# A change to a kernel

A Trainium2 kernel in raw Bass for eight cores. Each change is traced through the code before it is run; then its result is given, and at the end why.

## The inputs

From the reference program:

~~~python
kernel_name = 'mk_macaron_d1_jaxref_1024_a3c2a1'
def setup_inputs(seed: int = 0):
    np.random.seed(seed)
    _w = jnp.asarray
    def _L0_attn_setup():
        import jax, jax.numpy as jnp
        import numpy as np
        import math
        N_HEADS, D_HEAD, D_MODEL = (16, 64, 1024)
        B, S = (4, 2048)
        NEG_MASK = -100000.0
        key = jax.random.key(seed)
        ks = jax.random.split(key, 9)
        bound = math.sqrt(6.0 / (D_MODEL + D_HEAD))
        def w(k):
            return jax.random.uniform(k, (N_HEADS, D_MODEL, D_HEAD), jnp.float32, -bound, bound)
        return {'x': jax.random.normal(ks[0], (B, S, D_MODEL), jnp.float32), 'Q_w': w(ks[1]), 'Q_b': jnp.zeros((N_HEADS, D_HEAD), jnp.float32), 'K_w': w(ks[2]), 'K_b': jnp.zeros((N_HEADS, D_HEAD), jnp.float32), 'V_w': w(ks[3]), 'V_b': jnp.zeros((N_HEADS, D_HEAD), jnp.float32), 'O_w': jax.random.uniform(ks[4], (N_HEADS, D_HEAD, D_MODEL), jnp.float32, -bound, bound), 'O_b': jnp.zeros((D_MODEL,), jnp.float32)}
    _L0_attn_in = _L0_attn_setup()
    def _L0_ffn_setup():
        import jax, jax.numpy as jnp
        import numpy as np
        D_MODEL, D_FF, RANK = (1024, 4096, 256)
        B, S = (4, 4096)
        key = jax.random.key(seed)
        ks = jax.random.split(key, 7)
        return {'x': jax.random.normal(ks[0], (B, S, D_MODEL), dtype=jnp.float32), 'U1': jax.random.normal(ks[1], (D_MODEL, RANK), dtype=jnp.float32) * 0.02, 'V1': jax.random.normal(ks[2], (RANK, D_FF), dtype=jnp.float32) * 0.02, 'b1': jnp.zeros((D_FF,), dtype=jnp.float32), 'U2': jax.random.normal(ks[3], (D_FF, RANK), dtype=jnp.float32) * 0.02, 'V2': jax.random.normal(ks[4], (RANK, D_MODEL), dtype=jnp.float32) * 0.02, 'b2': jnp.zeros((D_MODEL,), dtype=jnp.float32)}
    _L0_ffn_in = _L0_ffn_setup()
    _d = {
        "L0_attn_x": _L0_attn_in["x"],
        "L0_attn_Q_w": _L0_attn_in["Q_w"],
        "L0_attn_Q_b": _L0_attn_in["Q_b"],
        "L0_attn_K_w": _L0_attn_in["K_w"],
        "L0_attn_K_b": _L0_attn_in["K_b"],
        "L0_attn_V_w": _L0_attn_in["V_w"],
        "L0_attn_V_b": _L0_attn_in["V_b"],
        "L0_attn_O_w": _L0_attn_in["O_w"],
        "L0_attn_O_b": _L0_attn_in["O_b"],
        "L0_ffn_U1": _L0_ffn_in["U1"],
        "L0_ffn_V1": _L0_ffn_in["V1"],
        "L0_ffn_b1": _L0_ffn_in["b1"],
        "L0_ffn_U2": _L0_ffn_in["U2"],
        "L0_ffn_V2": _L0_ffn_in["V2"],
        "L0_ffn_b2": _L0_ffn_in["b2"],
    }
    _x0 = _d["L0_attn_x"]
    _d["L0_attn_x"] = jax.random.normal(jax.random.fold_in(jax.random.key(seed), 1), (8, 2048, 1024), dtype=_x0.dtype)
    del _x0
    return _d
~~~

## The kernel

This version passes the check below. Parts that the changes do not touch are left out, as marked.

~~~python
import numpy as np
import ml_dtypes
import concourse.bass as bass
import concourse.mybir as mybir
from concourse.bass_utils import run_bass_kernel_spmd
F32 = mybir.dt.float32
BF16 = mybir.dt.bfloat16
AF = mybir.ActivationFunctionType
OP = mybir.AluOpType
AX = mybir.AxisListType
S = 2048
D = 1024
NM = D // 128
NP = 8
RK = 256
DF = 4096
NF = DF // 128
TC = 512
NCH = S // TC
EPS = 1e-5
KB = 1024
LAG = 3
C_B1, C_B2, C_QB, C_KB, C_OB, NCOL = 0, 32, 40, 48, 56, 64
class Signal:
    def __init__(self, name, step=1):
        self.name, self.step = name, step
        self.sem, self.n, self.value = None, 0, {}
    def begin(self, nc):
        self.sem, self.n = (nc.alloc_semaphore(self.name) if nc else None), 0
    def mark(self, key):
        self.n += self.step
        self.value[key] = self.n
        return self.sem, self.step
    def at(self, key):
        return self.sem, self.value.get(key, 0)
class Counting:
    def same(self, *args, **kw):
        return self
# ... lines 39 to 41 left out
    def __init__(self, e):
        self.e, self.seen = e, {}
    def wait_ge(self, sem, value):
        if value > self.seen.get(id(sem), 0):
            self.seen[id(sem)] = value
            self.e.wait_ge(sem, value)
def build_nc():
    nc = bass.Bass("TRN2", target_bir_lowering=False, dynamic_dma_scratch_size=2048)
    def dram(name, shape, dt=F32, kind="ExternalInput"):
        return nc.dram_tensor(name, shape, dt, kind=kind).ap()
# ... lines 52 to 70 left out
    def region(size):
        o = pos[0]
        pos[0] += size
        assert pos[0] <= 229344, pos[0]
        return o
    def at(name, shape, dt, off):
        return nc.alloc_sbuf_tensor_at(name, [128] + shape, dt, offset=off)
    R_X, R_YB, R_AT = region(64 * KB), region(32 * KB), region(32 * KB)
    R_V, R_QK, R_PT, R_W = region(24 * KB), region(24 * KB), region(8 * KB), region(16 * KB)
    R_SQ, R_RS, R_VAR = region(8 * KB), region(4 * KB), region(4 * KB)
    R_C = region(5 * KB)
# ... lines 82 to 89 left out
    cols = at("cols", [NCOL], F32, R_C + 2 * KB)
# ... lines 91 to 97 left out
    nmax = small[:, 9:17]
    ucol = small[:, 17:21]
    nbias = small[:, 21:25]
    ps = nc.alloc_psum_tensor("ps", [128, 8, 512], F32)
    u1b = at("u1b", [NM, RK], BF16, R_PT)
    v2b = at("v2b", [2, D], BF16, R_PT + 4 * KB)
    v1b = at("v1b", [8, 2, 512], BF16, R_AT)
    u2b = at("u2b", [NF, RK], BF16, R_AT + 16 * KB)
    NST = 6
    stg = at("stg", [NST, 1024], F32, R_V)
    hb = at("hb", [4, TC], BF16, R_QK)
    pb = at("pb", [2, 2, TC], BF16, R_QK + 4 * KB)
    qm = at("qm", [2, 2, TC], BF16, R_QK + 8 * KB)
    sq1 = at("sq1", [NM, TC], BF16, R_W + 8 * KB)
    V = [at(f"V{i}", [16, 2, 192], BF16, R_V + 12 * KB * i) for i in range(2)]
    QZ = [at(f"QZ{i}", [2, S], BF16, R_QK + 12 * KB * i) for i in range(2)]
    KM = [at(f"KM{i}", [S], BF16, R_QK + 12 * KB * i + 8 * KB) for i in range(2)]
    pt = at("pt", [4, 2, TC], BF16, R_PT)
    wqk = at("wqk", [2, NM, 128], BF16, R_W)
    wvb = at("wvb", [NM, 256], BF16, R_W + 4 * KB)
    wst = at("wst", [2, NM, 128], F32, R_W + 8 * KB)
    nsq_a = at("nsq_a", [4, TC], BF16, R_SQ)
    nsq_b = at("nsq_b", [4, TC], BF16, R_PT)
    LR = [at("LR0", [TC], F32, R_RS + 2 * KB), at("LR1", [TC], F32, R_VAR + 2 * KB)]
    wo = at("wo", [NM, NP, 128], BF16, R_W)
    wos = at("wos", [3, NP, 128], F32, R_V)
    xb3 = [at("xb3a", [NM, TC], BF16, R_QK + 12 * KB), at("xb3b", [NM, TC], BF16, R_V)]
    u1c = at("u1c", [NM, RK], BF16, R_QK + 20 * KB)
    pb2 = at("pb2", [2, 2, TC], BF16, R_V + 8 * KB)
    v1c = at("v1c", [8, 2, 512], BF16, R_YB)
    u2c = at("u2c", [NF, RK], BF16, R_YB + 16 * KB)
    v2c = at("v2c", [2, D], BF16, R_V + 12 * KB)
    qm2 = at("qm2", [2, 2, TC], BF16, R_V + 16 * KB)
    hb2 = at("hb2", [4, TC], BF16, R_PT)
    def flat(ap):
        return ap.rearrange("p a b -> p (a b)")
    def tiles(n, c):
        return (yb[:, c] if n < 3 else xb3[c % 2][:, :, :]), (sq1 if n == 1 and c else sq)
    plan = []
    def do(name, *args):
        plan.append((name,) + args)
    bank_n = [0]
    def main_bank():
        bank_n[0] += 1
        return 6 + bank_n[0] % 2
    def side_bank():
        return 6 + (bank_n[0] + 1) % 2
    def qk_units(p, which, ch, q="dve"):
        b = main_bank()
        for k in range(NM):
            do("qk", p, which, ch, k, b, q)
            yield
    def v_units(gr, kt0):
        b = main_bank()
        for u in range(8):
            do("v", gr, kt0, u, b)
            yield
    def o_units(c, m, b=None):
        b = main_bank() if b is None else b
        for k in range(NP):
            do("o", c, m, k, b)
            yield
    def norm_units(p, which, ch):
        do("norm", p, which, ch, side_bank())
        yield
    def bound_units(p):
        do("bound_out", p, side_bank())
        yield
    def center_units(pieces):
        do("center", tuple(pieces), side_bank())
        yield
        yield
    def qk_pieces(p):
        return [("q", p), ("k", p)]
    def v_pieces(gr):
        return [("v", gr, 0), ("v", gr, 1)]
    def mid(p, main, which):
        for u, _ in enumerate(main, 1):
            yield
            if u == 4:
                for w, ch in which:
                    yield from norm_units(p, w, ch)
    def go(units):
        for _ in units:
            pass
    extra = {}
    def put(c, s, name, *args):
        extra.setdefault(NF * c + s, []).append((name,) + args)
    def ffn_steps(n):
        g_end = NCH * NF
        for g in range(g_end + 2):
            if g < g_end:
                do("v1", n, g)
            for name, *args in extra.pop(g, []):
                if name == "go":
                    go(args[0]())
                else:
                    do(name, *args)
            if g >= 2:
                u = g - 2
                if u % NF == 1:
                    do("u2", n, u - 1)
                if u % NF:
                    do("u2", n, u)
        assert not extra
# ... lines 203 to 220 left out
        for m in range(8):
            put(c, 3 + (3 * m) // 2, "tile", 1, c - 1, m, (7, 5, 6)[m % 3])
            if m % 2:
                put(c, 3 + (3 * m) // 2, "prep", 2, c - 1, m // 2)
        put(c, 17, "stat", 2, c - 1, 7, 5)
        if c + 1 < NCH:
            for i in range(4):
                put(c, 14 + i, "prep", 1, c + 1, i)
            put(c, 20, "stat", 1, c + 1, 6, 7)
        put(c, 23, "break1", c, 5, 6)
        for m in range(8):
            put(c, 26 + (3 * m) // 4, "scale", c - 1, m)
    put(1, 9, "keep")
    put(1, 20, "v_ones", 0)
    put(2, 18, "v_ones", 1)
    put(2, 20, "q_zeros", 1)
    put(3, 1, "load_qk", 0, 0)
    put(3, 1, "load_qk", 0, 1)
    put(3, 1, "load_vb", 0)
    put(3, 1, "load_cf")
    for w in range(2):
        put(3, 6 + w, "cast_qk", 0, w)
    put(3, 14, "go", lambda: center_units(qk_pieces(0)))
    for j in range(2):
        put(3, 14, "load_v", 0, j)
        put(3, 20, "cast_v", 0, j)
    put(3, 22, "go", lambda: center_units(v_pieces(0)))
    for kt in (0, 2):
        put(3, 23, "go", lambda kt=kt: v_units(0, kt))
    for w in range(2):
        put(3, 24, "load_qk", 1, w)
    ffn_steps(1)
    do("q_zeros", 0)
    go(qk_units(0, 0, 0))
    for m in range(NM):
        do("tile", 1, 3, m, (5, 3, 4, 0, 1, 2)[m % 6])
        if m % 2:
            do("prep", 2, 3, m // 2)
    for kt in (4, 6, 8):
        go(v_units(0, kt))
    do("stat", 2, 3, 5, 3)
    do("root2")
    go(qk_units(0, 1, 0, "act"))
    go(mid(0, qk_units(0, 0, 1), [(0, 0)]))
    for m in range(NM):
        do("scale", 3, m)
    go(mid(0, qk_units(0, 1, 1, "act"), [(1, 0)]))
    go(mid(0, qk_units(0, 0, 2), [(0, 1)]))
# ... lines 269 to 276 left out
    ORDER = [(0, 0), (1, 0), (0, 1), (1, 1), (2, 0), (2, 1), (3, 0), (3, 1)]
# ... lines 278 to 283 left out
    NS = len(steps)
    pair_end = {p: max(i for i in range(NS) if steps[i][0] == p) for p in range(NP)}
# ... lines 286 to 293 left out
        def last_norm():
            yield from norms[7]
            do("bound", p + 1)
        side = dict(zip((1, 2, 4, 5, 6, 7, 8) if gr < 4 else (1, 2, 3, 4, 5, 6, 7), norms))
        after = {}
# ... lines 299 to 371 left out
    def pull(upto):
        nonlocal acc
        while acc < upto:
            if next(win, "end") == "end":
                return
            acc += 1
# ... lines 378 to 430 left out
    signals = []
    def signal(name, step=1):
        signals.append(Signal(name, step))
        return signals[-1]
# ... lines 435 to 439 left out
    kept = {n: signal("kept_" + n, 16) for n in ("v1", "u2", "u1", "v2")}
    again = {n: signal("again_" + n, 16) for n in ("v1", "u2", "u1", "v2")}
    stored = signal("stored", 16)
    u1_colsum, mean_mm, square_mm, u1_mm, v1_mm, u2_mm, v2_mm = (signal(n) for n in (
        "u1_colsum", "mean_mm", "square_mm", "u1_mm", "v1_mm", "u2_mm", "v2_mm"))
    center_mm, qk_mm, v_mm, norm_mm, bound_mm, s_mm, av_mm, o_mm = (signal(n) for n in (
        "center_mm", "qk_mm", "v_mm", "norm_mm", "bound_mm", "s_mm", "av_mm", "o_mm"))
    sq_act, mean_sq, root_ln, root, gelu, qm_act, k_act = (signal(n) for n in (
        "sq_act", "mean_sq", "root_ln", "root", "gelu", "qm_act", "k_act"))
    bound_ln, bound_root, exped, den_ln, den_inv = (signal(n) for n in (
        "bound_ln", "bound_root", "exped", "den_ln", "den_inv"))
    u1_cast, u1_ready, v1_cast, v2_cast, b2_half = (signal(n) for n in (
        "u1_cast", "u1_ready", "v1_cast", "v2_cast", "b2_half"))
    xb_dve, sq_dve, var_dve, pb_dve, qm_dve, x_add, y_dve = (signal(n) for n in (
        "xb_dve", "sq_dve", "var_dve", "pb_dve", "qm_dve", "x_add", "y_dve"))
    centered, qk_dve, nsq_dve, nmax_dve, bound_dve, nbias_dve, v_dve, attn_dve, wo_dve, x_attn = (
        signal(n) for n in ("centered", "qk_dve", "nsq_dve", "nmax_dve", "bound_dve", "nbias_dve",
                            "v_dve", "attn_dve", "wo_dve", "x_attn"))
    eps_set, u2_cast, xb_pool, sq_pool, w_cast, ones_set, zeros_set, masked, y_pool = (signal(n) for n in (
        "eps_set", "u2_cast", "xb_pool", "sq_pool", "w_cast", "ones_set", "zeros_set", "masked", "y_pool"))
    def xb_made(n, c, i):
        return (xb_pool if n == 2 and c == NCH - 1 else xb_dve).at((n, c, i))
    def sq_made(n, c, i):
        if (n, c) == (1, 0) or (n, c) == (2, NCH - 1):
            return sq_act.at((n, c, i))
        return (sq_dve if n == 1 else sq_pool).at((n, c, i))
    def y_made(c, m):
        return (y_pool if c == NCH - 1 and m % 2 else y_dve).at((c, m))
    def root_made(n, c):
        if n == 1:
            return root.at((1, c - 1) if c else (1, -1))
        if n == 2:
            return root.at((1, c + 1))
        return root.at((3, c))
    def qk_made(p, which, ch):
        return (k_act if which == 1 and p == 0 else qk_dve).at((p, which, ch))
    def pt_made(i):
        return (masked if steps[i][3] >= steps[i][4] - 2 else exped).at(i)
    def sq_before(n, c):
        if n == 1:
            return (1, c - 1) if c > 1 else None
        if n == 2:
            return (2, c - 1) if c else (1, 0)
        return (3, c - 1) if c else None
    STG = [("u1", 0), ("u1", 1)] + [(k, j) for j in range(8) for k in ("v1", "u2")] + [("v2", 0), ("v2", 1)]
    SLOT = {key: n % NST for n, key in enumerate(STG)}
    STG_CAST = {"u1": u1_ready, "v1": v1_cast, "u2": u2_cast, "v2": v2_cast}
    PIECE = {("q", p): (0, wqk[:, 0]) for p in range(NP)} | {("k", p): (1, wqk[:, 1]) for p in range(NP)} | {
        ("v", gr, j): (j, wvb[:, :, 128 * j:128 * (j + 1)]) for gr in range(4) for j in range(2)}
    FFN = {1: (u1b, v1b, u2b, v2b, hb, pb, qm), 3: (u1c, v1c, u2c, v2c, hb2, pb2, qm2)}
    def tensor(e):
        w = Waiter(e)
        freed = {}
        def bank(b):
            if b in freed:
                sig, key = freed[b]
                w.wait_ge(*sig.at(key))
        def sums(n, c, b, src, sig):
            for k in range(NM):
                if sig is mean_mm:
                    w.wait_ge(*xb_made(n, c, k // 2))
                else:
                    w.wait_ge(*sq_made(n, c, k // 2))
                i = e.matmul(ps[:, b, :], ones, src[:, k, :], start=(k == 0), stop=(k == NM - 1))
            i.then_inc(*sig.mark((n, c)))
        def u1_half(n, c, m, b):
            bank(b)
            if n == 1:
                w.wait_ge(*u1_ready.at(1))
            else:
                w.wait_ge(*again["u1"].at(0))
            u1 = FFN[n][0]
            for k in range(NM):
                i = e.matmul(ps[:, b, :], u1[:, k, 128 * m:128 * (m + 1)], tiles(n, c)[0][:, k, :],
                             start=(k == 0), stop=(k == NM - 1))
            i.then_inc(*u1_mm.mark((n, c, m)))
            freed[b] = pb_dve, (n, c, m)
# ... lines 517 to 522 left out
        def first_sums(i, b, src):
            for k in (2 * i, 2 * i + 1):
                mm = e.matmul(ps[:, b, :], ones, src[:, k, :], start=(k == 0), stop=(k == NM - 1))
            return mm
        for i in range(4):
            w.wait_ge(*xb_dve.at((1, 0, i)))
            mm = first_sums(i, 5, yb[:, 0])
            if i == 3:
                mm.then_inc(*mean_mm.mark((1, 0)))
                w.wait_ge(*sq_act.at((1, 0, i)))
                first_sums(i, 6, sq).then_inc(*square_mm.mark((1, 0)))
            w.wait_ge(*u1_ready.at(1))
            for m in range(2):
# ... lines 536 to 538 left out
                if i == 3:
                    mm.then_inc(*u1_mm.mark((1, 0, m)))
            if i < 3:
                w.wait_ge(*sq_act.at((1, 0, i)))
# ... lines 543 to 545 left out
        for name, *a in plan:
# ... lines 547 to 580 left out
            elif name == "tile":
# ... lines 582 to 591 left out
                e.matmul(ps[:, b, :], v2[:, 1, 128 * m:128 * (m + 1)], qmn[:, c % 2, 1, :],
                         start=False, stop=True).then_inc(*v2_mm.mark((n, c, m)))
                freed[b] = x_add, (n, c, m)
            elif name == "stat":
# ... lines 596 to 623 left out
            elif name == "center":
                pieces, b = a
                for n, key in enumerate(pieces):
                    w.wait_ge(*w_cast.at(key))
                    bank(b)
                    for k in range(NM):
# ... lines 630 to 633 left out
            elif name == "qk":
                p, which, ch, k, b, q = a
                if k == 0:
                    w.wait_ge(*centered.at(("qk"[which], p)))
                    for m in range(NM):
                        w.wait_ge(*y_made(ch, m))
# ... lines 640 to 644 left out
            elif name == "norm":
                p, which, ch, b = a
                w.wait_ge(*nsq_dve.at((p, which, ch)))
                bank(b)
                nsq = nsq_b if p == 0 else nsq_a
                e.matmul(ps[:, b, :], blk2, nsq[:, NSQ[p, which, ch] % 4, :],
                         start=True, stop=True).then_inc(*norm_mm.mark((p, which, ch)))
                freed[b] = nmax_dve, (p, which, ch)
            elif name == "bound_out":
# ... lines 654 to 658 left out
                e.matmul(ps[:, b, 1:2], sel[:, 1, :], ucol[:, 3:4],
                         start=True, stop=True).then_inc(*bound_mm.mark(p))
                freed[b] = nbias_dve, p
            elif name == "v":
                gr, kt0, u, b = a
                if u == 0:
                    w.wait_ge(*centered.at(("v", gr, 1)))
                    for m in range(NM):
                        w.wait_ge(*y_made(kt0 // 4, m))
                    bank(b)
                kt = kt0 + u // 4
                o, t = 256 * (u // 4), 128 * (kt % 4)
                for k in (2 * (u % 4), 2 * (u % 4) + 1):
                    i = e.matmul(ps[:, b, o:o + 256], yb[:, kt // 4, k, t:t + 128], wvb[:, k, :],
                                 start=(k == 0), stop=(k == NM - 1))
                if u == 7:
                    i.then_inc(*v_mm.mark((gr, kt0)))
                    freed[b] = v_dve, (gr, kt0)
            elif name == "s":
                i = a[0]
                p, c, h, r, n, it = steps[i]
                s, sl = (p + 1) % 2, i % 2
                lo = 256 if r == n - 1 else 0
                for which in range(2):
                    for ch in range(4):
                        w.wait_ge(*qk_made(p, which, ch))
                if i >= 2:
                    w.wait_ge(*exped.at(i - 2))
                else:
                    bank(2 * sl)
                    bank(2 * sl + 1)
                for j in range(2):
                    kt = 2 * r + j
                    mm = e.matmul(ps[:, 2 * sl + j, lo:TC], KM[s][:, 128 * kt:128 * (kt + 1)],
                                  QZ[s][:, h, TC * c + lo:TC * (c + 1)], start=True, stop=True)
                mm.then_inc(*s_mm.mark(i))
                freed[2 * sl] = freed[2 * sl + 1] = exped, i
            elif name == "av":
                i = a[0]
                p, c, h, r, n, it = steps[i]
                gr, pr = p // 2, p % 2
                b = 4 + it % 2
                if r == 0:
                    bank(b)
                w.wait_ge(*pt_made(i))
                w.wait_ge(*v_dve.at((gr, 2 * r)))
                w.wait_ge(*ones_set.at(1))
                for j in range(2):
                    kt = 2 * r + j
                    lo = max(0, 128 * (kt - 4 * c))
                    mm = e.matmul(ps[:, b, lo:TC], V[gr % 2][:, kt, pr, 64 * h:64 * h + 128], pt[:, i % 4, j, lo:TC],
                                  start=(kt == 0), stop=(kt == 4 * c + 3), skip_group_check=True)
                mm.then_inc(*av_mm.mark(i))
                freed[b] = attn_dve, (p, c, h)
            elif name == "o":
                c, m, k, b = a
                if k == 0:
                    w.wait_ge(*wo_dve.at(m))
                    bank(b)
                for h in range(2):
                    w.wait_ge(*attn_dve.at((k, c, h)))
                i = e.matmul(ps[:, b, :], wo[:, m, k, :], attn[:, c, k, :], start=(k == 0), stop=(k == NP - 1))
                if k == NP - 1:
                    i.then_inc(*o_mm.mark((c, m)))
                    freed[b] = x_attn, (c, m)
    def scalar(e):
        w = Waiter(e)
        def mean_square(n, c):
            s = 1 if n == 2 else 0
            w.wait_ge(*mean_mm.at((n, c)))
            if n == 2:
                for m in range(NM):
                    w.wait_ge(*y_made(c - 1, m))
            else:
                w.wait_ge(*pb_dve.at((n, c - 1, 1)))
            e.activation(rstd[:, s, :], ps[:, MEAN_BANK[n, c], :], AF.Square).then_inc(*mean_sq.mark((n, c)))
        def inverse(lo, hi, key):
            e.activation(var[:, lo:hi, :], var[:, lo:hi, :], AF.Ln, bias=epsc).then_inc(*root_ln.mark(key))
            w.wait_ge(*root_ln.at(key))
            e.activation(rstd[:, lo:hi, :], var[:, lo:hi, :], AF.Exp, scale=-0.5).then_inc(*root.mark(key))
        w.wait_ge(*eps_set.at(0))
        e.activation(small[:, 25:26], epsc, AF.Ln)
        for i in range(4):
# ... lines 742 to 748 left out
        for name, *a in plan:
            if name == "v1":
# ... lines 751 to 753 left out
                if n == 1 or g >= 4:
                    w.wait_ge(*u2_mm.at((n, g - 4)))
                else:
                    w.wait_ge(*av_mm.at(NS - 1))
                w.wait_ge(*ld_cols.at(0))
                e.activation(FFN[n][4][:, g % 4, :], ps[:, g % 3, :], AF.Gelu_apprx_tanh,
                             bias=cols[:, C_B1 + fc:C_B1 + fc + 1]).then_inc(*gelu.mark((n, g)))
            elif name == "u2":
                n, g = a
                c, fc = divmod(g, NF)
                if fc == NF - 1:
                    w.wait_ge(*u2_mm.at((n, g)))
                    if c >= 2:
                        w.wait_ge(*v2_mm.at((n, c - 2, NM - 1)))
                    elif n == 3:
                        w.wait_ge(*av_mm.at(NS - 1))
# ... lines 770 to 789 left out
                inverse(lo, hi, (1, c))
            elif name == "root2":
                w.wait_ge(*var_dve.at((2, NCH - 1)))
                inverse(1, 2, (1, NCH))
            elif name == "root3":
                w.wait_ge(*var_dve.at((3, 0)))
                inverse(0, 1, (3, 0))
            elif name == "break3":
                c = a[0]
                w.wait_ge(*var_dve.at((3, c + 1)))
                inverse(0, 1, (3, c + 1))
            elif name == "qk":
                p, which, ch, k, b, q = a
                if k == NM - 1 and q == "act":
                    w.wait_ge(*qk_mm.at((p, which, ch)))
                    w.wait_ge(*zeros_set.at((1, 1)))
                    e.activation(KM[1][:, TC * ch:TC * (ch + 1)], ps[:, b, :], AF.Identity,
                                 bias=cols[:, C_KB + p:C_KB + p + 1]).then_inc(*k_act.mark((p, which, ch)))
            elif name == "bound":
                p = a[0]
                w.wait_ge(*bound_dve.at((p, 2)))
                e.activation(ucol[:, 3:4], ucol[:, 2:3], AF.Ln).then_inc(*bound_ln.mark(p))
                w.wait_ge(*bound_ln.at(p))
                e.activation(ucol[:, 3:4], ucol[:, 3:4], AF.Exp, scale=0.5).then_inc(*bound_root.mark(p))
            elif name == "s":
                i = a[0]
                p, c, h, r, n, it = steps[i]
                lo = 256 if r == n - 1 else 0
                w.wait_ge(*s_mm.at(i))
                if i >= 4:
                    w.wait_ge(*av_mm.at(i - 4))
                else:
                    for key in ("v1", "u2", "u1", "v2"):
                        w.wait_ge(*kept[key].at(0))
                w.wait_ge(*nbias_dve.at(p))
                e.activation(pt[:, i % 4, :, lo:TC], ps[:, 2 * (i % 2):2 * (i % 2) + 2, lo:TC], AF.Exp,
                             bias=nbias[:, 2 * (p % 2) + h:2 * (p % 2) + h + 1],
                             scale=0.125).then_inc(*exped.mark(i))
            elif name == "av":
                i = a[0]
                p, c, h, r, n, it = steps[i]
                if r == n - 1:
                    q = it % 2
                    w.wait_ge(*av_mm.at(i))
                    if it >= 2:
                        w.wait_ge(*attn_dve.at(UNIT[it - 2]))
                    else:
                        for m in range(NM):
# ... lines 838 to 840 left out
            elif name == "invert":
                p, c, h, r, n, it = steps[a[0]]
                half = LR[it % 2][64 * h:64 * h + 64, :]
                w.wait_ge(*den_ln.at((p, c, h)))
                e.activation(half, half, AF.Exp, scale=-1.0).then_inc(*den_inv.mark((p, c, h)))
    def vector(e):
        w = Waiter(e)
        def cast_x(n, c, i):
            xb = tiles(n, c)[0]
            e.tensor_copy(xb[:, 2 * i:2 * i + 2, :], x[:, c, 2 * i:2 * i + 2, :]).then_inc(*xb_dve.mark((n, c, i)))
        def variance(n, c):
            s = 1 if n == 2 else 0
            w.wait_ge(*mean_sq.at((n, c)))
            w.wait_ge(*square_mm.at((n, c)))
            e.tensor_tensor(var[:, s, :], ps[:, SQUARE_BANK[n, c], :], rstd[:, s, :],
                            OP.subtract).then_inc(*var_dve.mark((n, c)))
        def scale_p(n, c, m, b):
            w.wait_ge(*u1_mm.at((n, c, m)))
            w.wait_ge(*root_made(n, c))
            if c >= 2:
                w.wait_ge(*v1_mm.at((n, NF * (c - 1) - 1)))
            elif n == 3:
                for j in range(5, 8):
                    w.wait_ge(*wo_dve.at(j))
            e.tensor_tensor(FFN[n][5][:, c % 2, m, :], ps[:, b, :], rstd[:, 0, :],
                            OP.mult).then_inc(*pb_dve.mark((n, c, m)))
        for i in range(2):
            w.wait_ge(*ld_stg[SLOT["u1", i]].at(("u1", i)))
            e.tensor_copy(flat(u1b[:, 4 * i:4 * i + 4, :]), stg[:, i, :]).then_inc(*u1_cast.mark(i))
        w.wait_ge(*ld_x[0][0].at(0))
        cast_x(1, 0, 0)
        w.wait_ge(*u1_colsum.at(0))
        for i in range(2):
            e.tensor_tensor(u1b[:, 4 * i:4 * i + 4, :], stg[:, i, :].rearrange("p (c r) -> p c r", c=4),
                            ps[:, 0:1, 0:RK].broadcast_to([128, 4, RK]),
                            OP.subtract).then_inc(*u1_ready.mark(i))
        for i in range(1, 4):
            w.wait_ge(*ld_x[0][i].at(0))
            cast_x(1, 0, i)
        variance(1, 0)
        def cast_v1(j):
            w.wait_ge(*ld_stg[SLOT["v1", j]].at(("v1", j)))
            e.tensor_copy(flat(v1b[:, j]), stg[:, SLOT["v1", j], :]).then_inc(*v1_cast.mark(j))
        cast_v1(0)
        for m in range(2):
            scale_p(1, 0, m, (7, 3)[m])
        w.wait_ge(*ld_cols.at(0))
        e.tensor_scalar(b2h, cols[:, C_B2:C_B2 + 8], 0.5, None, OP.mult).then_inc(*b2_half.mark(0))
        u1_bank = {}
        for name, *a in plan:
            if name == "u2":
                n, g = a
                c, fc = divmod(g, NF)
                if fc == NF - 1:
                    w.wait_ge(*u2_mm.at((n, g)))
                    if c >= 2:
                        w.wait_ge(*v2_mm.at((n, c - 2, NM - 1)))
                    elif n == 3:
                        w.wait_ge(*av_mm.at(NS - 1))
                    e.tensor_scalar(FFN[n][6][:, c % 2, 0, :], ps[:, 3, :], 0.5, None,
                                    OP.mult).then_inc(*qm_dve.mark((n, c)))
            elif name == "cast_w":
                cast_v1(a[0])
            elif name == "cast_v2":
                for r in range(2):
                    w.wait_ge(*ld_stg[SLOT["v2", r]].at(("v2", r)))
                    e.tensor_copy(v2b[:, r, :], stg[:, SLOT["v2", r], :]).then_inc(*v2_cast.mark(r))
            elif name == "prep":
                n, c, i = a
                if n == 1:
# ... lines 911 to 915 left out
                    t = yb[:, c, 2 * i:2 * i + 2, :]
                    e.tensor_tensor(sq1[:, 2 * i:2 * i + 2, :], t, t, OP.mult).then_inc(*sq_dve.mark((n, c, i)))
                elif n == 2 and c < NCH - 1:
                    w.wait_ge(*x_add.at((1, c, 2 * i + 1)))
                    w.wait_ge(*u1_mm.at((1, c, 1)))
                    cast_x(n, c, i)
                elif n == 3:
                    w.wait_ge(*x_attn.at((c, 2 * i + 1)))
                    if c == 0:
                        w.wait_ge(*s_mm.at(pair_end[6]))
                    elif c == 1:
                        for j in range(5, 8):
                            w.wait_ge(*wo_dve.at(j))
                    else:
                        w.wait_ge(*u1_mm.at((3, c - 2, 1)))
# ... lines 931 to 950 left out
            elif name == "tile":
                n, c, m, b = a
                w.wait_ge(*v2_mm.at((n, c, m)))
                w.wait_ge(*b2_half.at(0))
                e.scalar_tensor_tensor(x[:, c, m, :], ps[:, b, :], b2h[:, m:m + 1], x[:, c, m, :],
                                       OP.add, OP.add).then_inc(*x_add.mark((n, c, m)))
            elif name == "scale":
                c, m = a
                if c < NCH - 1 or m % 2 == 0:
# ... lines 960 to 963 left out
                    e.tensor_tensor(yb[:, c, m, :], x[:, c, m, :], rstd[:, 1, :],
                                    OP.mult).then_inc(*y_dve.mark((c, m)))
            elif name == "center":
                pieces, b = a
                w.wait_ge(*center_mm.at(pieces))
                for n, key in enumerate(pieces):
                    slot, dst = PIECE[key]
                    e.tensor_tensor(dst, wst[:, slot],
                                    ps[:, b:b + 1, 128 * n:128 * n + 128].broadcast_to([128, NM, 128]),
                                    OP.subtract).then_inc(*centered.mark(key))
            elif name == "qk":
                p, which, ch, k, b, q = a
                if k < NM - 1:
                    continue
                s, csl = (p + 1) % 2, slice(TC * ch, TC * (ch + 1))
                n = NSQ[p, which, ch] % 4
                nsq = nsq_b if p == 0 else nsq_a
                if q == "dve":
                    w.wait_ge(*qk_mm.at((p, which, ch)))
                    if p < 2:
                        w.wait_ge(*zeros_set.at((s, 1)))
                    else:
                        w.wait_ge(*s_mm.at(pair_end[p - 2]))
                    w.wait_ge(*ld_cols.at(0))
                    if which == 0:
                        for h in range(2):
                            r = slice(64 * h, 64 * h + 64)
                            i = e.tensor_scalar(QZ[s][r, h, csl], ps[r, b, :], cols[r, C_QB + p:C_QB + p + 1],
                                                None, OP.add)
                    else:
                        i = e.tensor_scalar(KM[s][:, csl], ps[:, b, :], cols[:, C_KB + p:C_KB + p + 1], None, OP.add)
                    i.then_inc(*qk_dve.mark((p, which, ch)))
                w.wait_ge(*qk_made(p, which, ch))
                if NSQ[p, which, ch] < 4:
                    for key in ("v1", "u2", "u1", "v2"):
                        w.wait_ge(*kept[key].at(0))
                else:
                    w.wait_ge(*norm_mm.at(NSQ_KEY[NSQ[p, which, ch] - 4]))
                if which == 0:
                    for h in range(2):
                        r = slice(64 * h, 64 * h + 64)
                        i = e.tensor_tensor(nsq[r, n, :], QZ[s][r, h, csl], QZ[s][r, h, csl], OP.mult)
                else:
                    i = e.tensor_tensor(nsq[:, n, :], KM[s][:, csl], KM[s][:, csl], OP.mult)
                i.then_inc(*nsq_dve.mark((p, which, ch)))
            elif name == "norm":
                p, which, ch, b = a
                w.wait_ge(*norm_mm.at((p, which, ch)))
                j = 4 * which + ch
                e.tensor_reduce(nmax[:, j:j + 1], ps[:, b, :], AX.X, OP.max).then_inc(*nmax_dve.mark((p, which, ch)))
            elif name == "bound":
                p = a[0]
                w.wait_ge(*nmax_dve.at((p, 1, 3)))
                e.tensor_reduce(ucol[:, 0:2], nmax.rearrange("p (a b) -> p a b", a=2), AX.X,
                                OP.max).then_inc(*bound_dve.mark((p, 0)))
                w.wait_ge(*bound_dve.at((p, 0)))
                e.scalar_tensor_tensor(ucol[:, 2:3], ucol[:, 0:1], 1e-12, ucol[:, 1:2],
                                       OP.max, OP.mult).then_inc(*bound_dve.mark((p, 1)))
                w.wait_ge(*bound_dve.at((p, 1)))
                e.tensor_scalar(ucol[:, 2:3], ucol[:, 2:3], 1e-30, None, OP.max).then_inc(*bound_dve.mark((p, 2)))
            elif name == "bound_out":
                p, b = a
                w.wait_ge(*bound_mm.at(p))
                if p >= 2:
                    w.wait_ge(*exped.at(pair_end[p - 2]))
                e.tensor_copy(nbias[:, 2 * (p % 2):2 * (p % 2) + 2], ps[:, b, 0:2]).then_inc(*nbias_dve.mark(p))
            elif name == "v":
                gr, kt0, u, b = a
                if u == 7:
                    w.wait_ge(*v_mm.at((gr, kt0)))
                    if gr < 2:
                        w.wait_ge(*ones_set.at(1))
                    else:
                        w.wait_ge(*av_mm.at(pair_end[2 * gr - 3]))
                    w.wait_ge(*ld_vb.at((gr, 1)))
                    dst = V[gr % 2][:, kt0:kt0 + 2, :, :].rearrange("p t a (h d) -> p (t a) h d", h=3)[:, :, 0:3:2, :]
                    e.tensor_tensor(dst, ps[:, b, :].rearrange("p (a h d) -> p a h d", a=4, h=2),
                                    vbr[:, :].rearrange("p (a h d) -> p a h d", a=4, h=2),
                                    OP.add).then_inc(*v_dve.mark((gr, kt0)))
            elif name == "multiply":
                p, c, h, r, n, it = steps[a[0]]
                vr = slice(64 * h, 64 * h + 64)
                w.wait_ge(*den_inv.at((p, c, h)))
                for key in ("v1", "u2", "u1", "v2"):
                    w.wait_ge(*kept[key].at(0))
                e.tensor_tensor(attn[vr, c, p, :], ps[vr, 4 + it % 2, :], LR[it % 2][vr, :],
                                OP.mult).then_inc(*attn_dve.mark((p, c, h)))
            elif name == "wo":
                m = a[0]
# ... lines 1053 to 1055 left out
                w.wait_ge(*v_mm.at((3, 14)))
                e.tensor_copy(wo[:, m], wos[:, m % 3]).then_inc(*wo_dve.mark(m))
            elif name == "o":
                c, m, k, b = a
                if k == NP - 1:
                    w.wait_ge(*o_mm.at((c, m)))
                    w.wait_ge(*ld_cols.at(0))
                    e.scalar_tensor_tensor(x[:, c, m, :], ps[:, b, :], cols[:, C_OB + m:C_OB + m + 1], x[:, c, m, :],
                                           OP.add, OP.add).then_inc(*x_attn.mark((c, m)))
    def gpsimd(e):
        w = Waiter(e)
        def cast_u2(j):
            w.wait_ge(*ld_stg[SLOT["u2", j]].at(("u2", j)))
            e.tensor_copy(flat(u2b[:, 4 * j:4 * j + 4, :]), stg[:, SLOT["u2", j], :]).then_inc(*u2_cast.mark(j))
        def cast_weight(key):
            slot, dst = PIECE[key]
            e.tensor_copy(dst, wst[:, slot]).then_inc(*w_cast.mark(key))
        e.memset(epsc, EPS).then_inc(*eps_set.mark(0))
        cast_u2(0)
        for name, *a in plan:
            if name == "cast_w":
                cast_u2(a[0])
            elif name == "prep":
# ... lines 1079 to 1081 left out
                if (n, c) == (2, NCH - 1):
                    w.wait_ge(*x_add.at((1, c, 2 * i + 1)))
                    w.wait_ge(*u1_mm.at((1, c, 1)))
                    e.tensor_copy(t, x[:, c, 2 * i:2 * i + 2, :]).then_inc(*xb_pool.mark((n, c, i)))
                elif n > 1:
                    w.wait_ge(*xb_dve.at((n, c, i)))
                    if sq_before(n, c):
                        w.wait_ge(*square_mm.at(sq_before(n, c)))
                    else:
                        for key in NSQ_KEY[-4:]:
                            w.wait_ge(*norm_mm.at(key))
                    e.tensor_tensor(sqn[:, 2 * i:2 * i + 2, :], t, t, OP.mult).then_inc(*sq_pool.mark((n, c, i)))
            elif name == "scale":
                c, m = a
                if c == NCH - 1 and m % 2:
                    w.wait_ge(*root_made(2, c))
                    w.wait_ge(*mean_mm.at((2, c)))
                    for i in range(4):
                        w.wait_ge(*sq_made(2, c, i))
                    e.tensor_tensor(yb[:, c, m, :], x[:, c, m, :], rstd[:, 1, :],
                                    OP.mult).then_inc(*y_pool.mark((c, m)))
            elif name == "v_ones":
                for key in STG[-NST:]:
                    w.wait_ge(*STG_CAST[key[0]].at(key[1]))
                e.memset(V[a[0]][:, :, :, 64:128], 1.0).then_inc(*ones_set.mark(a[0]))
            elif name == "q_zeros":
                s = a[0]
                if s == 0:
                    w.wait_ge(*u2_mm.at((1, NCH * NF - 1)))
                    w.wait_ge(*gelu.at((1, NCH * NF - 1)))
                    w.wait_ge(*w_cast.at(("v", 0, 1)))
                else:
                    w.wait_ge(*ones_set.at(1))
                w.wait_ge(*sq_pool.at((2, s and 1 or 2, 3)))
                for h in range(2):
                    if h:
                        w.wait_ge(*zeros_set.at((s, 0)))
                    e.memset(QZ[s][64 - 64 * h:128 - 64 * h, h, :], 0.0).then_inc(*zeros_set.mark((s, h)))
                w.wait_ge(*zeros_set.at((s, 1)))
            elif name == "cast_qk":
                p, which = a
                key = ("qk"[which], p)
                w.wait_ge(*ld_wst[which].at(key))
                if p:
                    w.wait_ge(*qk_mm.at((p - 1, which, NCH - 1)))
                cast_weight(key)
            elif name == "cast_v":
                gr, j = a
                w.wait_ge(*ld_wst[j].at(("v", gr, j)))
                if gr:
                    w.wait_ge(*v_mm.at((gr - 1, 14)))
                cast_weight(("v", gr, j))
            elif name == "s":
                i = a[0]
                p, c, h, r, n, it = steps[i]
                if r >= n - 2:
                    f = 0 if r == n - 2 else 2
                    v = pt[:, i % 4, :, :].rearrange("p a (b t) -> p (a b) t", t=128)[:, f:f + 6:5, :]
                    w.wait_ge(*exped.at(i))
                    e.tensor_tensor(v, v, mask, OP.mult).then_inc(*masked.mark(i))
    def sync(e):
        w = Waiter(e)
        staged = []
        stood = {}
        def load_x(c, i):
            e.dma_start(x[:, c, 2 * i:2 * i + 2, :], d_x[c, :, 2 * i:2 * i + 2, :]).then_inc(*ld_x[c][i].mark(0))
        def stage(key, src):
            n = len(staged)
            if n >= NST:
                was = STG[n - NST]
                w.wait_ge(*STG_CAST[was[0]].at(was[1]))
            assert STG[n] == key
            staged.append(key)
            e.dma_start(stg[:, n % NST, :], src).then_inc(*ld_stg[n % NST].mark(key))
        def load_w(j):
            stage(("v1", j), flat(d_v1[j]))
            stage(("u2", j), flat(d_u2[j]))
        def load_weight(key, src):
            slot = PIECE[key][0]
            if slot in stood:
                w.wait_ge(*centered.at(stood[slot]))
            else:
                w.wait_ge(*square_mm.at((1, NCH - 1)))
            stood[slot] = key
            e.dma_start(wst[:, slot], src).then_inc(*ld_wst[slot].mark(key))
        def load_wo(m):
            if m >= 3:
                w.wait_ge(*wo_dve.at(m - 3))
            w.wait_ge(*av_mm.at(pair_end[5]))
            e.dma_start(wos[:, m % 3], d_wo[m]).then_inc(*ld_wos[m % 3].mark(m))
        e.dma_start(cbf[:, :, :], d_cb).then_inc(*ld_cb.mark(0))
        for i in range(2):
            stage(("u1", i), flat(d_u1[i]))
        for i in range(4):
            load_x(0, i)
        e.dma_start(cols[:, :], d_cols).then_inc(*ld_cols.mark(0))
        for j in range(4):
            load_w(j)
        for i in range(2):
            load_x(1, i)
        for name, *a in plan:
# ... lines 1183 to 1189 left out
            elif name == "keep":
                w.wait_ge(*v1_cast.at(7))
                w.wait_ge(*u2_cast.at(7))
                w.wait_ge(*u1_ready.at(1))
                w.wait_ge(*v2_cast.at(1))
                e.dma_start(s_v1, v1b[:, :, :, :]).then_inc(*kept["v1"].mark(0))
                e.dma_start(s_u2, u2b[:, :, :]).then_inc(*kept["u2"].mark(0))
                e.dma_start(s_u1, u1b[:, :, :]).then_inc(*kept["u1"].mark(0))
                e.dma_start(s_v2, v2b[:, :, :]).then_inc(*kept["v2"].mark(0))
            elif name == "load_qk":
                p, which = a
# ... lines 1201 to 1204 left out
            elif name == "load_vb":
                gr = a[0]
                if gr:
                    w.wait_ge(*v_dve.at((gr - 1, 14)))
                for j in range(2):
                    e.dma_start(vbr[:, 256 * j:256 * (j + 1)],
# ... lines 1211 to 1238 left out
    MEAN_BANK, SQUARE_BANK = {(1, 0): 5}, {(1, 0): 6}
    NSQ, NSQ_KEY = {}, []
    UNIT = {it: (p, c, h) for p, c, h, r, n, it in steps}
# ... lines 1242 to 1265 left out
    def proj(w):
        w = w.transpose(1, 0, 2).reshape(NM, 128, NP, 128)
        return np.ascontiguousarray(w.transpose(2, 1, 0, 3))
    cols = np.zeros((128, NCOL), np.float32)
# ... lines 1270 to 1283 left out
        u1=c(f("ffn_U1").reshape(2, 4, 128, RK).transpose(0, 2, 1, 3)),
        v1=c(f("ffn_V1").reshape(2, 128, 8, 512).transpose(2, 1, 0, 3)),
        u2=c(f("ffn_U2").reshape(8, 4, 128, RK).transpose(0, 2, 1, 3)),
        v2=c(f("ffn_V2").reshape(2, 128, D)),
        wq=proj(f("attn_Q_w")), wk=proj(f("attn_K_w")), wv=proj(f("attn_V_w")),
        wo=c(f("attn_O_w").reshape(NP, 128, NM, 128).transpose(2, 1, 0, 3)),
        cols=cols, vb=c(f("attn_V_b").reshape(1, D)),
        cbf=cbf.astype(ml_dtypes.bfloat16), cf=cf)
    return [dict(common, x=c(x[b].reshape(NCH, TC, NM, 128).transpose(0, 3, 2, 1))) for b in range(8)]
def kernel(**inputs):
    in_maps = host_inputs(inputs)
    nc = build_nc()
    res = run_bass_kernel_spmd(nc, in_maps, core_ids=list(range(8)))
    out = np.empty((8, S, D), np.float32)
    for b in range(8):
        out[b] = res.results[b]["out"].transpose(0, 3, 2, 1).reshape(S, D)
    return out
~~~

## The check

Each version is built for the chip and then run in the instruction-level simulator with its race detector on. The run must end, and the outputs must be finite and agree with the reference within bounds. A version can fail by a data race, a semaphore race, a deadlock, NaN or inf, wrong values, a read of memory that it has not written, or a refusal by the build. The simulator fills memory that was never written with NaN and refuses most reads of bytes that still belong to an earlier tile.

## Change 1, to the kernel above

~~~diff
--- before.py
+++ after.py
@@ -110,8 +110,10 @@
     qm = at("qm", [2, 2, TC], BF16, R_QK + 8 * KB)
     sq1 = at("sq1", [NM, TC], BF16, R_W + 8 * KB)
     V = [at(f"V{i}", [16, 2, 192], BF16, R_V + 12 * KB * i) for i in range(2)]
-    QZ = [at(f"QZ{i}", [2, S], BF16, R_QK + 12 * KB * i) for i in range(2)]
-    KM = [at(f"KM{i}", [S], BF16, R_QK + 12 * KB * i + 8 * KB) for i in range(2)]
+    QD = [at(f"QD{i}", [2, S], BF16, R_QK + 12 * KB * i) for i in range(2)]
+    KX = [at(f"KX{i}", [S], BF16, R_QK + 12 * KB * i + 8 * KB) for i in range(2)]
+    qk_a = at("qk_a", [2, TC], BF16, R_SQ + 4 * KB)
+    qk_b = at("qk_b", [2, TC], BF16, R_QK)
     pt = at("pt", [4, 2, TC], BF16, R_PT)
     wqk = at("wqk", [2, NM, 128], BF16, R_W)
     wvb = at("wvb", [NM, 256], BF16, R_W + 4 * KB)
@@ -233,7 +235,6 @@
     put(1, 9, "keep")
     put(1, 20, "v_ones", 0)
     put(2, 18, "v_ones", 1)
-    put(2, 20, "q_zeros", 1)
     put(3, 1, "load_qk", 0, 0)
     put(3, 1, "load_qk", 0, 1)
     put(3, 1, "load_vb", 0)
@@ -250,7 +251,6 @@
     for w in range(2):
         put(3, 24, "load_qk", 1, w)
     ffn_steps(1)
-    do("q_zeros", 0)
     go(qk_units(0, 0, 0))
     for m in range(NM):
         do("tile", 1, 3, m, (5, 3, 4, 0, 1, 2)[m % 6])
@@ -452,11 +452,11 @@
         "u1_cast", "u1_ready", "v1_cast", "v2_cast", "b2_half"))
     xb_dve, sq_dve, var_dve, pb_dve, qm_dve, x_add, y_dve = (signal(n) for n in (
         "xb_dve", "sq_dve", "var_dve", "pb_dve", "qm_dve", "x_add", "y_dve"))
-    centered, qk_dve, nsq_dve, nmax_dve, bound_dve, nbias_dve, v_dve, attn_dve, wo_dve, x_attn = (
-        signal(n) for n in ("centered", "qk_dve", "nsq_dve", "nmax_dve", "bound_dve", "nbias_dve",
+    centered, qk_dve, placed, nsq_dve, nmax_dve, bound_dve, nbias_dve, v_dve, attn_dve, wo_dve, x_attn = (
+        signal(n) for n in ("centered", "qk_dve", "placed", "nsq_dve", "nmax_dve", "bound_dve", "nbias_dve",
                             "v_dve", "attn_dve", "wo_dve", "x_attn"))
-    eps_set, u2_cast, xb_pool, sq_pool, w_cast, ones_set, zeros_set, masked, y_pool = (signal(n) for n in (
-        "eps_set", "u2_cast", "xb_pool", "sq_pool", "w_cast", "ones_set", "zeros_set", "masked", "y_pool"))
+    eps_set, u2_cast, xb_pool, sq_pool, w_cast, ones_set, masked, y_pool = (signal(n) for n in (
+        "eps_set", "u2_cast", "xb_pool", "sq_pool", "w_cast", "ones_set", "masked", "y_pool"))
     def xb_made(n, c, i):
         return (xb_pool if n == 2 and c == NCH - 1 else xb_dve).at((n, c, i))
     def sq_made(n, c, i):
@@ -681,16 +681,16 @@
                 lo = 256 if r == n - 1 else 0
                 for which in range(2):
                     for ch in range(4):
-                        w.wait_ge(*qk_made(p, which, ch))
+                        w.wait_ge(*placed.at((p, which, ch)))
                 if i >= 2:
                     w.wait_ge(*exped.at(i - 2))
                 else:
                     bank(2 * sl)
                     bank(2 * sl + 1)
                 for j in range(2):
-                    kt = 2 * r + j
-                    mm = e.matmul(ps[:, 2 * sl + j, lo:TC], KM[s][:, 128 * kt:128 * (kt + 1)],
-                                  QZ[s][:, h, TC * c + lo:TC * (c + 1)], start=True, stop=True)
+                    half = slice(64 * j, 64 * j + 64)
+                    mm = e.matmul(ps[:, 2 * sl + j, lo:TC], KX[s][half, 128 * (2 * r + h):128 * (2 * r + h + 1)],
+                                  QD[s][half, h, TC * c + lo:TC * (c + 1)], start=True, stop=True)
                 mm.then_inc(*s_mm.mark(i))
                 freed[2 * sl] = freed[2 * sl + 1] = exped, i
             elif name == "av":
@@ -802,8 +802,11 @@
                 p, which, ch, k, b, q = a
                 if k == NM - 1 and q == "act":
                     w.wait_ge(*qk_mm.at((p, which, ch)))
-                    w.wait_ge(*zeros_set.at((1, 1)))
-                    e.activation(KM[1][:, TC * ch:TC * (ch + 1)], ps[:, b, :], AF.Identity,
+                    if NSQ[p, which, ch] >= 2:
+                        w.wait_ge(*placed.at(NSQ_KEY[NSQ[p, which, ch] - 2]))
+                    for key in ("v1", "u2", "u1", "v2"):
+                        w.wait_ge(*kept[key].at(0))
+                    e.activation(qk_b[:, NSQ[p, which, ch] % 2, :], ps[:, b, :], AF.Identity,
                                  bias=cols[:, C_KB + p:C_KB + p + 1]).then_inc(*k_act.mark((p, which, ch)))
             elif name == "bound":
                 p = a[0]
@@ -976,36 +979,41 @@
                 if k < NM - 1:
                     continue
                 s, csl = (p + 1) % 2, slice(TC * ch, TC * (ch + 1))
-                n = NSQ[p, which, ch] % 4
-                nsq = nsq_b if p == 0 else nsq_a
+                num = NSQ[p, which, ch]
+                n = num % 4
+                nsq, plain = (nsq_b, qk_b[:, num % 2, :]) if p == 0 else (nsq_a, qk_a[:, num % 2, :])
+                if num < 4:
+                    for key in ("v1", "u2", "u1", "v2"):
+                        w.wait_ge(*kept[key].at(0))
                 if q == "dve":
                     w.wait_ge(*qk_mm.at((p, which, ch)))
-                    if p < 2:
-                        w.wait_ge(*zeros_set.at((s, 1)))
-                    else:
-                        w.wait_ge(*s_mm.at(pair_end[p - 2]))
                     w.wait_ge(*ld_cols.at(0))
-                    if which == 0:
-                        for h in range(2):
-                            r = slice(64 * h, 64 * h + 64)
-                            i = e.tensor_scalar(QZ[s][r, h, csl], ps[r, b, :], cols[r, C_QB + p:C_QB + p + 1],
-                                                None, OP.add)
-                    else:
-                        i = e.tensor_scalar(KM[s][:, csl], ps[:, b, :], cols[:, C_KB + p:C_KB + p + 1], None, OP.add)
-                    i.then_inc(*qk_dve.mark((p, which, ch)))
+                    if num >= 2:
+                        w.wait_ge(*placed.at(NSQ_KEY[num - 2]))
+                    col = (C_KB if which else C_QB) + p
+                    e.tensor_scalar(plain, ps[:, b, :], cols[:, col:col + 1], None,
+                                    OP.add).then_inc(*qk_dve.mark((p, which, ch)))
                 w.wait_ge(*qk_made(p, which, ch))
-                if NSQ[p, which, ch] < 4:
-                    for key in ("v1", "u2", "u1", "v2"):
-                        w.wait_ge(*kept[key].at(0))
-                else:
-                    w.wait_ge(*norm_mm.at(NSQ_KEY[NSQ[p, which, ch] - 4]))
+                if p >= 2:
+                    w.wait_ge(*s_mm.at(pair_end[p - 2]))
+                elif p == 1:
+                    w.wait_ge(*gelu.at((1, NCH * NF - 1)))
+                    w.wait_ge(*u2_mm.at((1, NCH * NF - 1)))
+                    w.wait_ge(*v2_mm.at((1, NCH - 1, NM - 1)))
                 if which == 0:
                     for h in range(2):
-                        r = slice(64 * h, 64 * h + 64)
-                        i = e.tensor_tensor(nsq[r, n, :], QZ[s][r, h, csl], QZ[s][r, h, csl], OP.mult)
+                        for half in range(2):
+                            i = e.tensor_copy(QD[s][64 * half:64 * half + 64, h, csl], plain[64 * h:64 * h + 64, :])
                 else:
-                    i = e.tensor_tensor(nsq[:, n, :], KM[s][:, csl], KM[s][:, csl], OP.mult)
-                i.then_inc(*nsq_dve.mark((p, which, ch)))
+                    to = KX[s][:, csl].rearrange("p (r h t) -> p r h t", r=2, h=2)
+                    of = plain.rearrange("p (r j t) -> p r j t", r=2, j=2)
+                    for h in range(2):
+                        for half in range(2):
+                            i = e.tensor_copy(to[64 * half:64 * half + 64, :, h, :], of[64 * h:64 * h + 64, :, half, :])
+                i.then_inc(*placed.mark((p, which, ch)))
+                if num >= 4:
+                    w.wait_ge(*norm_mm.at(NSQ_KEY[num - 4]))
+                e.tensor_tensor(nsq[:, n, :], plain, plain, OP.mult).then_inc(*nsq_dve.mark((p, which, ch)))
             elif name == "norm":
                 p, which, ch, b = a
                 w.wait_ge(*norm_mm.at((p, which, ch)))
@@ -1104,20 +1112,6 @@
                 for key in STG[-NST:]:
                     w.wait_ge(*STG_CAST[key[0]].at(key[1]))
                 e.memset(V[a[0]][:, :, :, 64:128], 1.0).then_inc(*ones_set.mark(a[0]))
-            elif name == "q_zeros":
-                s = a[0]
-                if s == 0:
-                    w.wait_ge(*u2_mm.at((1, NCH * NF - 1)))
-                    w.wait_ge(*gelu.at((1, NCH * NF - 1)))
-                    w.wait_ge(*w_cast.at(("v", 0, 1)))
-                else:
-                    w.wait_ge(*ones_set.at(1))
-                w.wait_ge(*sq_pool.at((2, s and 1 or 2, 3)))
-                for h in range(2):
-                    if h:
-                        w.wait_ge(*zeros_set.at((s, 0)))
-                    e.memset(QZ[s][64 - 64 * h:128 - 64 * h, h, :], 0.0).then_inc(*zeros_set.mark((s, h)))
-                w.wait_ge(*zeros_set.at((s, 1)))
             elif name == "cast_qk":
                 p, which = a
                 key = ("qk"[which], p)
~~~

### Trace

1. The diff, in order.
   - QZ and KM become QD[i] ([2,S], 8 KiB) and KX[i] ([S], 4 KiB) at the same offsets. Staging is added: qk_a (2 KiB at R_SQ+4 KiB) and qk_b (2 KiB at R_QK).
   - Both `q_zeros` plan entries go.
   - Signal `placed` is added; `zeros_set` is removed.
   - PE "s" waits `placed` and uses 64-row operands.
   - ACT "qk" writes qk_b.
   - DVE "qk" writes staging, copies into QD or KX, then squares the staging into nsq.
   - The Pool `q_zeros` branch goes.

2. Values. For h, QD[s][half, h] gets `plain[64*h:64*h+64]` in both halves. For a chunk of 512 keys, `of` is (r=2, j=2, t=128) and `to` is (r=2, h=2, t=128).
   - The copy sends `of[64h.., r, half]` to `to[64*half.., r, h]`. Columns 128*(2r+h) at rows 64j therefore hold head h of key tile 2r+j.
   - "s" reads `KX[s][half, 128*(2*r+h):...]` and `QD[s][half, h, ...]` with half = j. For r=0, h=1, j=1 that is columns 128..255, rows 64..127: head 1 of tile 1.
   - At r=7 the columns start at 1792+128h, inside 2048. The 64-term product equals the old zero-padded 128-term one.
   - The squares come from `plain`, which holds both heads on their own rows, so `blk2` gives the same norms.

3. Operand legality. Both matmul operands start at partition 0 or at 64, a legal row position per the Trainium skill's TensorE page. Could the two row tiles collide in PSUM? They write banks 2*sl and 2*sl+1, which differ. Reuse of a bank waits `exped.at(i - 2)`. Only the second increments, and that page says matmuls complete in program order, so one increment covers both. The copies move 64 partitions between starts 0 and 64, have one SBUF input each, and carry at most two free dims.

4. Writing qk_b for p=0. R_QK..+2 KiB was hb slots 0 and 1. Is the last u2 read over?
   - On DVE, plan "u2" with fc=31 waits `u2_mm.at((n, g))`, g=127, before any qk entry. ACT makes the same wait. The gelu writes precede those matmuls. Removing `zeros_set` loses nothing here.
   - pb and qm lie at +4 KiB and above, so the pending "tile" reads of qm for chunk 3 are untouched.

5. Reuse of qk_b slots. ACT waits only `placed` of num-2, yet the DVE square reads `plain` after that mark. Does ACT overwrite a slot still being squared?
   - The printed order is (0,0,0)=0, (0,1,0)=1, (0,0,1)=2, (0,1,1)=3, (0,0,2)=4.
   - ACT writes number 3 after `qk_mm.at((0,1,1))`. The plan line `mid(0, qk_units(0, 1, 1, "act"), [(1, 0)])` puts norm (0,1,0) after the fourth unit. There PE waits `nsq_dve.at((p, which, ch))`, number 1, before k=4..7, and qk_mm comes from k=7. The chain is square 1, PE, qk_mm, ACT, so it is ordered.
   - Number 1 needs no predecessor. Numbers 5 and 7 have their plan lines among 269 to 276, left out; the printed lag (number 4 carries norm 2) is what would cover them. No printed line contradicts it.
   - DVE's own rewrite of a slot needs the same chain behind its square. For p=0, number 2 carries norm 0 and number 4 carries norm 2, so qk_mm again follows the square.

6. Same-engine reads. The copies and the square wait `qk_made`, the completion of whichever engine wrote `plain`. That closes the stale-read hazard the skill warns of for consecutive DVE operations. Copies write disjoint rows or columns, and `placed` rides on the last one of an in-order queue.

7. Placement for p=0 goes to s=1, R_QK+12..24 KiB, with no extra wait. Who held it? Of the printed allocations, hb, pb and qm end at 12 KiB; xb3a and u1c belong to layer 3. The old code cleared QZ[1] at plan point (2,20), so that part was already free in the middle of layer 1. Every byte of QD and KX read is now written by copies: two halves, two heads, four chunks. "s" waits all eight `placed` keys.

8. Placement for p=1 goes to s=0, R_QK..+12 KiB, over hb, pb, qm and qk_b.
   - It waits gelu 127, u2_mm 127 and `v2_mm.at((1, 3, 7))`. The pb readers (v1) precede these on PE; qm's last reader is that v2_mm. Those wait targets are issued before the p=1 products, so no cycle arises.
   - QD[0] head 0, chunk 0 covers qk_b slot 0. Its p=0 readers are earlier DVE instructions, covered by DVE's own wait for the p=0 `norm_mm`, which PE issues behind `nsq_dve`; ACT's writes went to slot 1 and were waited through `qk_made`.
   - For p>=2, `s_mm.at(pair_end[p - 2])` frees the slot.

9. Writing qk_a at R_SQ+4..6 KiB. The declaration of sq is left out; taken as the whole 8 KiB R_SQ, is it dead?
   - The last layer-2 reader is square_mm (2,3), planned before "root2" and awaited by the DVE variance step. The p=1 write also waits a later qk_mm.
   - At the other end, Pool writes sq for (3,0) after `norm_mm` of `NSQ_KEY[-4:]`. The last norm waits the last nsq_dve, which follows the last copy and the last read of qk_a on DVE. Here the copies come before the square.
   - nsq_a ends at R_SQ+4 KiB, so the two do not overlap.

10. Waits that left with `q_zeros`. On Pool they were u2_mm 127, gelu 127, w_cast, ones_set 1, sq_pool and `zeros_set` itself. Does a later Pool instruction lean on them? "prep" waits xb_dve with square_mm or norm_mm, or for (2,3) x_add and u1_mm; "scale" waits root, mean_mm and sq_made; `cast_qk` waits ld_wst and qk_mm; `cast_v` waits ld_wst and v_mm; the mask waits exped. V's consumers wait `ones_set.at(1)` themselves. None depends on the removed waits.

11. Progress. `placed` of num-2 is always an earlier DVE entry. The norm_mm wait of num-4 moved after placement, so PE scores need less than before. The `kept` waits moved earlier, but those DMAs depend only on weight casts.

12. Weighing. The riskiest access is ACT's rewrite of a qk_b slot behind a `placed` mark that precedes the square. The norm inside `mid` closes it for number 3, and the same pattern is expected for the unprinted numbers 5 and 7. Every other new access ends on a wait or, for the p=0 placement, on bytes that were already free. The forecast is a pass, with a data race as the residual risk.

Verdict before the run: it passes the check (chance of passing: 77 in 100).

### Result

The version passed the check. It also gave the right result on a Trainium2 chip.

## Why change 1 passed

A near version failed with a data race:

~~~text
RaceCondition: Single-core race (core 0)
WRITE(qk_b_70) without proper synchronization with prior op READ(v2b_55) which is PE instruction #817, but this WRITE is only synchronized with PE instructions through #816.
Prior Instruction I-1392 :  PE Matmult out=[dt.float32@ps_set+2560:[[4096, 128], [1, 512]]] in=[dt.bfloat16@qm_61_set+1024:[[2048, 128], [1, 512]], dt.bfloat16@v2b_55_set:[[2048, 128], [1, 128]]] start_tensor_calc=True stop_tensor_calc=False tile_size=(128, 128) tile_position=(0, 0) 
[cut]
~~~

From that version to this one:

~~~diff
--- before.py
+++ after.py
@@ -114,5 +114,5 @@
     KX = [at(f"KX{i}", [S], BF16, R_QK + 12 * KB * i + 8 * KB) for i in range(2)]
     qk_a = at("qk_a", [2, TC], BF16, R_SQ + 4 * KB)
-    qk_b = at("qk_b", [2, TC], BF16, R_PT + 4 * KB)
+    qk_b = at("qk_b", [2, TC], BF16, R_QK)
     pt = at("pt", [4, 2, TC], BF16, R_PT)
     wqk = at("wqk", [2, NM, 128], BF16, R_W)
~~~

The change adds a staging tile, `qk_b`, which is written at p = 0 while layer 1's last "tile" matmuls are still to come: `go(qk_units(0, 0, 0))` stands before the `do("tile", 1, 3, m, ...)` loop. Its place therefore matters most.

This version puts it at `R_QK`, 2 KiB, over slots 0 and 1 of `hb`. The readers of `hb` are the u2 matmuls, and before any "qk" entry DVE has met `w.wait_ge(*u2_mm.at((n, g)))` at fc = NF - 1, n = 1, g = 127. ACT has the same wait. Later tiles read `qm` (+8 KiB) and `v2b`, which do not overlap.

The near version put `qk_b` at `R_PT + 4 * KB`, the start of `v2b` (4 KiB). Its message names exactly that: WRITE(qk_b_70) against READ(v2b_55) by PE #817, with the write synchronized only through #816. The "qk" branch waits for `qk_mm` and `kept`; `kept` covers only the DMA's read of `v2b`, not the matmuls'.

The deciding rule, from the code and the message: a compute write over an alias needs a wait, drain or barrier that reaches the last earlier reader of the old bytes that it overwrites. Only the one offset line differs between the versions.

The trace in hindsight. The forecast was right. Step 4 decided it: `hb` is dead after u2_mm 127, while of `R_QK` the pending tiles read only `qm`, which lies higher.

One sentence of step 11 is false, without effect on the verdict: the `norm_mm` wait of num-4 already stood after the writes of QZ and KM and after the `qk_dve` mark, and "s" waited for `qk_made`, so the PE scores do not need less than before; they now wait for the copies as well. 

Step 5 leaned on left-out lines for numbers 5 and 7 and was marked so. Step 9 took the size of `sq` as an assumption, and step 7 the owner of R_QK + 12 KiB in layer 1 from printed allocations alone. The pass settles these three for the check. The chip run shows a right result, not that every ordering holds.

To carry over. When a new staging tile aliases an older one, list every later reader of the old bytes in each engine's issue order, and find a wait before the first new write that reaches the last of them; a wait on a DMA that saved the old tile does not cover the matmuls still reading it.
